# A change to a kernel

A Trainium2 kernel in Tile for eight cores. Each change is traced through the code before it is run; then its result is given, and at the end why.

## The inputs

From the reference program:

~~~python
kernel_name = 'mk_prb_d1_jaxref_r4_92c536'
~~~

The reference program's inputs, by name, type and shape, before any split over the cores:

~~~text
L0_attn_x: bfloat16 [4, 1024, 256]
L0_attn_W_qkv: bfloat16 [256, 768]
L0_attn_b_qkv: bfloat16 [768]
L0_attn_W_out: bfloat16 [256, 256]
L0_attn_b_out: bfloat16 [256]
L0_ffn_w_gate: bfloat16 [16, 256]
L0_ffn_w1_e: bfloat16 [16, 128, 256]
L0_ffn_w3_e: bfloat16 [16, 128, 256]
L0_ffn_w2_e: bfloat16 [16, 256, 128]
L0_ffn_w1_s: bfloat16 [256, 256]
L0_ffn_w3_s: bfloat16 [256, 256]
L0_ffn_w2_s: bfloat16 [256, 256]
~~~

## The kernel

This version passes the check below. Parts that the changes do not touch are left out, as marked.

~~~python
import contextlib
import numpy as np
import ml_dtypes
import concourse.bass as bass
import concourse.tile as tile
from concourse import mybir
AF = mybir.ActivationFunctionType
OP = mybir.AluOpType
BF = mybir.dt.bfloat16
F32 = mybir.dt.float32
I32 = mybir.dt.int32
AX = mybir.AxisListType
ET = mybir.EngineType
C0 = 54.0
BMAX = 128.0
MMAX = 10.0
# ... lines 17 to 19 left out
def _tables():
# ... lines 21 to 23 left out
    for gg in range(2):
        for j in range(4):
            for r in range(16):
                src = 16 * (4 * gg + j)
# ... lines 28 to 34 left out
    cf = np.zeros((128, 16), np.float32)
# ... lines 36 to 43 left out
    tb = np.zeros((128, 2, 1024), np.float32)
    for p in range(128):
        tb[p, 0] = cos[p % 8]
        tb[p, 1] = sin[p % 8]
    return cb.astype(bf), cf, tb.astype(bf)
def kernel(tc: tile.TileContext, ins: dict, outs: list) -> None:
# ... lines 50 to 61 left out
    with contextlib.ExitStack() as es:
        cp = es.enter_context(tc.sbuf_pool(name="const", bufs=1))
        wk = es.enter_context(tc.sbuf_pool(name="work", bufs=3))
        pp = es.enter_context(tc.psum_pool(name="ps", bufs=2))
        dp = es.enter_context(tc.tile_pool(name="dram", bufs=1, space=bass.MemoryType.DRAM))
        BUFS = {"s": 2, "g": 1, "u": 1, "a0": 1, "a1": 1}
        def ps(shape, dtype, tag, name):
            return pp.tile(shape, dtype, tag=tag, bufs=BUFS[tag], name=name)
        xt = cp.tile([128, 8, 256], BF, name="xt")
        cb = cp.tile([128, NCB], BF, name="cb")
        brow = cp.tile([6, 128], BF, name="brow")
        cf = cp.tile([128, 16], F32, name="cf")
        wn = cp.tile([128, 2, 768], BF, name="wn")
        tb = cp.tile([128, 2, 1024], BF, name="tb")
# ... lines 76 to 83 left out
        tq = cp.tile([128, 2, 512], BF, name="tq")
        xo = cp.tile([128, 4, 256], BF, name="xo")
        ones = cp.tile([128, 128], BF, name="ones")
        warm = cp.tile([128, 1], F32, name="warm")
        epst = cp.tile([128, 1], F32, name="epst")
        zb = cp.tile([128, 512], BF, name="zb")
# ... lines 90 to 95 stand in the diff
                eng.dma_start(out=xt[:, 2 * b : 2 * b + 2, :], in_=x2[b * 256 : (b + 1) * 256, :].rearrange("(t p) c -> p t c", p=128))
            nc.gpsimd.dma_start(out=cb[:], in_=cb_d[:, :])
            nc.gpsimd.dma_start(out=brow[:], in_=bqkv[:].rearrange("(o n) -> o n", n=128))
# ... lines 99 to 111 stand in the diff
            nc.gpsimd.dma_start(out=xo[:], in_=x2[bass.ds(own, 512), :].rearrange("(t p) c -> p t c", p=128))
            nc.sync.dma_start_transpose(out=xrT[:], in_=x2[bass.ds(own, 512), :])
            nc.sync.dma_start_transpose(out=wgT[:], in_=wg[:, :])
            nc.sync.dma_start_transpose(out=w1T[:, :, 2048:2304], in_=w1s[:, :])
            nc.sync.dma_start_transpose(out=w3T[:, :, 2048:2304], in_=w3s[:, :])
            nc.sync.dma_start_transpose(out=w2T[:, 16:18, :], in_=w2s[:, :])
            def swap(c0, c1):
                nc.sync.dma_start(out=wx[0:64, :, c0:c1], in_=w1T[64:128, :, c0:c1])
                nc.sync.dma_start(out=wx[64:128, :, c0:c1], in_=w3T[0:64, :, c0:c1])
# ... lines 121 to 130 left out
                    swap(q * 512 - 512, q * 512)
            swap(1536, 2048)
        ident = cb[:, 0:128]
        bm8 = cb[:, 640:648]
        def sel(gg, s):
            return cb[:, 128 + gg * 256 + s * 128 : 256 + gg * 256 + s * 128]
# ... lines 137 to 265 stand in the diff
                for i in range(12):
                    nc.tensor.matmul(pn[:, i, hg * 8 : hg * 8 + 8], lhsT=sq[hg][:, i * 128 : (i + 1) * 128], rhs=bm8, start=True, stop=True)
# ... lines 268 to 305 stand in the diff
            M = wk.tile([128, 4, 128], F32, name="M", bufs=1)
            nc.vector.memset(M[:], 0.0)
            for g in range(4):
                for j in range(4):
                    rs = slice(64 * (j // 2), 64 * (j // 2) + 64)
                    for qt in range(4):
                        sp = ps([128, 2, 512], F32, "s", "sp")
                        for hf in range(2):
                            nc.tensor.matmul(sp[:, hf, :], lhsT=Qz[rs, g, j % 2, qt * 128 : (qt + 1) * 128], rhs=Kf[rs, g, hf * 512 : (hf + 1) * 512], start=True, stop=True)
                        nc.vector.tensor_reduce(out=M[:, qt, 32 * j + 16 : 32 * j + 17], in_=sp[:].rearrange("p a b -> p (a b)"), axis=AX.X, op=OP.max)
                MT = ps([128, 512], F32, "g", "MT")
                for qt in range(4):
                    nc.tensor.transpose(MT[:, qt * 128 : (qt + 1) * 128], M[:, qt, :], idf[:])
                for jj in range(2):
                    nc.vector.scalar_tensor_tensor(out=Qz[:, g, jj, :], in0=MT[:], scalar=cf[:, 2 + jj : 3 + jj], in1=Qz[:, g, jj, :], op0=OP.mult, op1=OP.add)
        cbc = [cp.tile([128, 4, 2, 16, 32], BF, name=f"cbc{c}") for c in range(2)]
        def gate():
            pg = ps([128, 128], F32, "u", "pg")
            for i in range(4):
                for k in range(2):
# ... lines 326 to 331 stand in the diff
            yield
            ro = cp.tile([128, 4], F32, name="ro")
            nc.vector.tensor_copy(out=ro[:], in_=rstd[:, bass.ds(half * 4, 4)])
            yield
            pgs = cp.tile([128, 5, 16], F32, name="pgs")
            V.tensor_copy(out=pgs[:], in_=pg[:, 0:80].rearrange("p (t e) -> p t e", e=16))
            yield
            lg = cp.tile([128, 4, 16], F32, name="lg")
            V.tensor_tensor(out=lg[:], in0=pgs[:, 4:5, :].to_broadcast([128, 4, 16]), in1=mo[:, :, 0:1].to_broadcast([128, 4, 16]), op=OP.mult)
            yield
            V.tensor_tensor(out=lg[:], in0=pgs[:, 0:4, :], in1=lg[:], op=OP.subtract)
            yield
            V.tensor_tensor(out=lg[:], in0=lg[:], in1=ro[:].unsqueeze(2).to_broadcast([128, 4, 16]), op=OP.mult)
            yield
            nc.scalar.activation(out=lg[:], in_=lg[:], func=AF.Tanh, scale=0.5)
            sc = cp.tile([128, 4, 4, 4], F32, name="sc")
            scf = sc[:].rearrange("p t g e -> p (t g e)")
            V.tensor_scalar(out=scf, in0=lg[:].rearrange("p t e -> p (t e)"), scalar1=0.5, scalar2=0.5, op0=OP.mult, op1=OP.add)
            yield
# ... lines 351 to 353 left out
            V.tensor_tensor(out=hi[:], in0=s2[:, :, :, 0], in1=s2[:, :, :, 1], op=OP.max)
            yield
            V.tensor_tensor(out=lo[:], in0=s2[:, :, :, 0], in1=s2[:, :, :, 1], op=OP.min)
            yield
            V.tensor_tensor(out=lo[:], in0=hi[:], in1=lo[:], op=OP.add)
            yield
# ... lines 360 to 362 left out
            V.tensor_tensor(out=gt1[:], in0=lo[:, :, 0], in1=lo[:, :, 1], op=OP.max)
            yield
            V.tensor_tensor(out=gsf, in0=hi[:, :, 0], in1=hi[:, :, 1], op=OP.add)
            yield
            V.tensor_tensor(out=gsf, in0=gsf, in1=gt1[:], op=OP.max)
            yield
            rk = cp.tile([128, 4, 4], F32, name="rk")
            cmp_ = cp.tile([128, 4, 4], F32, name="cmp_")
            V.memset(rk[:], 0.0)
            yield
# ... lines 373 to 401 left out
            for i in range(4):
                V.match_replace(out=rep[:, i, :], in_to_replace=m8[:, i, :], in_values=mk[:, i, :], imm_value=-2.0)
                yield
            cw = cp.tile([128, 4, 16], F32, name="cw")
            V.scalar_tensor_tensor(out=cw[:], in0=rep[:], scalar=-2.0, in1=sc[:].rearrange("p t g e -> p t (g e)"), op0=OP.is_equal, op1=OP.mult)
            yield
            cw4 = cw[:].rearrange("p t (g e) -> p t g e", e=4)
            V.tensor_tensor(out=cw4, in0=cw4, in1=al[:].unsqueeze(3).to_broadcast([128, 4, 4, 4]), op=OP.mult)
            yield
            ws = cp.tile([128, 4], F32, name="ws")
            V.tensor_reduce(out=ws[:], in_=cw[:], axis=AX.X, op=OP.add)
            yield
            V.tensor_scalar(out=ws[:], in0=ws[:], scalar1=1e-6, scalar2=2.0, op0=OP.add, op1=OP.mult)
            yield
            V.reciprocal(out=ws[:], in_=ws[:])
            yield
            cwb = cp.tile([128, 4, 16], BF, name="cwb")
            V.tensor_tensor(out=cwb[:], in0=cw[:], in1=ws[:].unsqueeze(2).to_broadcast([128, 4, 16]), op=OP.mult)
            yield
            cT = cp.tile([128, 2, 32], BF, name="cT")
            V.transpose(out=cT[:].rearrange("p c k -> p (c k)"), in_=cwb[:].rearrange("p t e -> p (t e)"))
            yield
            cd = dp.tile([2, 128, 32], BF, name="cd")
            G.dma_start(out=cd[:].rearrange("c r k -> r c k"), in_=cT[:])
            for c in range(2):
                G.dma_start(
                    out=cbc[c][:].rearrange("p a t e k -> p (a t e k)"),
                    in_=cd[c].rearrange("r k -> (r k)").rearrange("(o n) -> o n", o=1).to_broadcast([128, 4096]),
                )
        gate_ops = gate()
        def adv(k):
            for _ in range(k):
# ... lines 434 to 447 stand in the diff
            for k in range(2):
                nc.vector.tensor_scalar(out=bvT[:, k, :], in0=ones[:], scalar1=bcol[:, 4 + k : 5 + k], scalar2=None, op0=OP.mult)
        def residual():
            pbo = ps([128, 256], F32, "u", "pbo")
            for k in range(2):
                nc.tensor.matmul(pbo[:], lhsT=bvT[:, k, :], rhs=wo[:, k, :], start=(k == 0), stop=False)
            nc.tensor.matmul(pbo[:], lhsT=ones[0:1, :], rhs=bor[0:1, :], start=False, stop=True)
            brd = cp.tile([128, 256], F32, name="brd")
            nc.scalar.copy(out=brd[:], in_=pbo[:])
            for i in range(4):
                nc.gpsimd.tensor_tensor(out=xres[:, i, :], in0=xo[:, i, :], in1=brd[:], op=OP.add)
        def gu_mm(gp, up, e, a, ts):
            for kk in range(4):
                for r, dst in ((0, gp), (1, up)):
                    src, w = (xoT, (w1T, w3T)[r]) if kk % 2 == r else (xs, wx)
                    rs = slice(64 * r, 64 * r + 64)
                    nc.tensor.matmul(dst[:, a, :], lhsT=w[rs, kk // 2, e * 128 : (e + 1) * 128], rhs=src[rs, kk // 2, ts], start=(kk == 0), stop=(kk == 3))
        def silu_u(gp, up, out_, shape, comb):
            uc = wk.tile(shape, BF, name="uc")
            if comb is None:
                nc.vector.tensor_scalar(out=uc[:], in0=up[:], scalar1=0.5, scalar2=None, op0=OP.mult)
            else:
                nc.vector.tensor_tensor(
                    out=uc[:].rearrange("p e (a k) -> p a e k", k=32), in0=up[:].rearrange("p e (a k) -> p a e k", k=32), in1=comb, op=OP.mult
                )
            t = wk.tile(shape, BF, name="t")
            nc.scalar.activation(out=t[:], in_=gp[:], func=AF.Tanh, scale=0.5)
            gc = wk.tile(shape, BF, name="gc")
            nc.vector.tensor_tensor(out=gc[:], in0=gp[:], in1=uc[:], op=OP.mult)
            nc.vector.scalar_tensor_tensor(out=out_, in0=t[:], scalar=1.0, in1=gc[:], op0=OP.add, op1=OP.mult)
        fresh = [True, True]
        ytile = [None]
        def y_mm(h, a, ts, e):
            for r in range(2):
                rs = slice(64 * r, 64 * r + 64)
                nc.tensor.matmul(acc[r][:, 0:256], lhsT=h[rs, a, ts], rhs=w2T[rs, e, :], start=fresh[r], stop=True, skip_group_check=True)
                fresh[r] = False
        hsh = [cp.tile([128, 2, 256], BF, name=f"hsh{c}") for c in range(2)]
        class Shared:
            def __init__(self, c):
                self.c = c
            def first(self):
                self.gp = ps([128, 2, 256], F32, "g", "gps")
                self.up = ps([128, 2, 256], F32, "u", "ups")
                gu_mm(self.gp, self.up, 16, 0, slice(self.c * 256, (self.c + 1) * 256))
            def second(self):
                gu_mm(self.gp, self.up, 17, 1, slice(self.c * 256, (self.c + 1) * 256))
# ... lines 495 to 498 left out
        class Group:
            def __init__(self, n):
                self.t, self.q = n // 4, n % 4
                self.ts = slice(self.t * 128, self.t * 128 + 128)
            def first(self):
                self.gp = ps([128, 4, 128], F32, "g", "gp")
                self.up = ps([128, 4, 128], F32, "u", "up")
                for a in range(2):
                    gu_mm(self.gp, self.up, 4 * self.q + a, a, self.ts)
            def second(self):
# ... lines 509 to 515 stand in the diff
                ytile[0] = self.t
                if self.q == 0:
                    for a in range(2):
                        y_mm(hsh[self.t // 2], a, slice((self.t % 2) * 128, (self.t % 2) * 128 + 128), 16 + a)
                for a in range(4):
                    y_mm(self.h, a, slice(0, 128), 4 * self.q + a)
# ... lines 522 to 524 left out
        on = [cp.tile([128, nq, 256], BF, name=f"on{c}") for c, (_, nq) in enumerate(chunks)]
        its = [(c, w, kt) for c, (_, nq) in enumerate(chunks) for w in range(2 * nq) for kt in range(8)]
        ptile = {}
        def scores(n):
            c, w, kt = its[n]
            q0, nq = chunks[c]
            ng = 2 // nq
            s = ps([128, 2, 512], F32, "s", "s")
            for i in range(ng):
                g = w * ng + i
                for r in range(2):
                    rs = slice(64 * r, 64 * r + 64)
                    nc.tensor.matmul(
                        s[:, r, i * 256 : i * 256 + 512 // ng], lhsT=Kf[rs, g, kt * 128 : (kt + 1) * 128],
# ... lines 539 to 546 stand in the diff
            c, w, kt = its[n]
            nq = chunks[c][1]
            p = ptile.pop(n)
            for b in range(8):
                if nq == 2:
                    head, slot = 4 * w + b // 2, b
                else:
                    slot = 4 * (b // 2 % 2) + 2 * (b // 4) + b % 2
                    head = 8 * w + slot
                o = 256 + slot * 17
                for r in range(2):
                    rs = slice(64 * r, 64 * r + 64)
                    nc.tensor.matmul(acc[r][:, o : o + 17], lhsT=p[rs, b * 128 : (b + 1) * 128], rhs=Va[rs, kt, head, :], start=fresh[r], stop=True, skip_group_check=True)
                    fresh[r] = False
            if kt == 7:
                last = n == 63
                pa = wk.tile([128, 392], F32, name="pa", bufs=2)
                lo = 0 if ytile[0] is not None and not last else 256
                nc.vector.tensor_copy(out=pa[:, lo:], in_=acc[0][:, lo:392])
                nc.vector.tensor_tensor(out=pa[:, lo:], in0=acc[1][:, lo:392], in1=pa[:, lo:], op=OP.add)
                po_ = pa[:, 256:392].rearrange("p (j q d) -> p j q d", j=8 // nq, q=nq)
                rl = wk.tile([128, 8 // nq, nq], F32, name="rl")
                nc.vector.reciprocal(out=rl[:], in_=po_[:, :, :, 16])
                wd = 128 // nq
                for q in range(nq):
                    nc.vector.tensor_tensor(
                        out=on[c][:, q, w * wd : (w + 1) * wd].rearrange("p (j d) -> p j d", d=16), in0=po_[:, :, q, 0:16],
                        in1=rl[:, :, q : q + 1].to_broadcast([128, 8 // nq, 16]), op=OP.mult,
                    )
                if ytile[0] is not None and not last:
                    yx = xres[:, ytile[0], :]
                    nc.gpsimd.tensor_tensor(out=yx, in0=pa[:, 0:256], in1=yx, op=OP.add)
                    ytile[0] = None
                fresh[:] = [True, True]
        oTs = [cp.tile([128, 2, nq, 128], BF, name=f"oT{c}") for c, (_, nq) in enumerate(chunks)]
        def out_t(c, ks, tag):
            nq = chunks[c][1]
            pt2 = ps([128, len(ks), nq, 128], BF, tag, "pt2")
            for i, k in enumerate(ks):
                for q in range(nq):
                    nc.tensor.transpose(pt2[:, i, q, :], on[c][:, q, k * 128 : (k + 1) * 128], ident)
            return pt2
        def out_c(c, ks, pt2):
            nc.vector.tensor_copy(out=oTs[c][:, ks[0] : ks[-1] + 1], in_=pt2[:])
        def out_mm(c, ks, po):
            for q in range(chunks[c][1]):
                for k in ks:
                    nc.tensor.matmul(po[:, q, :], lhsT=oTs[c][:, k, q, :], rhs=wo[:, k, :], start=(k == 0), stop=(k == 1))
        def out_add(c, po):
            q0, nq = chunks[c]
            nc.vector.tensor_tensor(out=mine[c][:], in0=po[:], in1=xres[:, q0 : q0 + nq, :], op=OP.add)
        def out_a(c):
            out_c(c, (0, 1), out_t(c, (0, 1), "u"))
        def out_b(c):
            po = ps([128, chunks[c][1], 256], F32, "u", "po")
            out_mm(c, (0, 1), po)
            out_add(c, po)
            send(c)
        def send(c):
            q0, nq = chunks[c]
            with tc.collective(replica_groups=[list(range(8))], shared_outs=[every[c][:]], sems=1) as cc:
                (recv,) = cc.sems
                inc = cc.remote_dma_broadcast_einops(every[c][:], mine[c][:].rearrange("p q f -> p (q f)"), remote_sem=recv, repeat="R p f -> S p R f")
                cc.wait_inc(recv, inc, acquire=[every[c][:]])
# ... lines 611 to 638 stand in the diff
            at.setdefault(start[m], []).append((gr.second, 1))
            at.setdefault(start[m], []).append((gr.act, 2))
            if ready[m] is not None:
                at.setdefault(ready[m], []).append((gr.third, 1))
# ... lines 643 to 680 stand in the diff
~~~

## The check

Each version is built for the chip and then run in the instruction-level simulator with its race detector on. The run must end, and the outputs must be finite and agree with the reference within bounds. A version can fail by a data race, a semaphore race, a deadlock, NaN or inf, wrong values, a read of memory that it has not written, or a refusal by the build. The simulator fills memory that was never written with NaN and refuses most reads of bytes that still belong to an earlier tile. Tile gives a tile its slot at its first write; tiles of one tag take their slots in the order in which the code first writes them, while other ready work may be reordered; a deadlock over slots is found when the kernel is built.

## Change 1, to the kernel above

~~~diff
--- before.py
+++ after.py
@@ -90,6 +90,23 @@
         w1f = w1e[:, :, :].rearrange("e f h -> (e f) h")
         w3f = w3e[:, :, :].rearrange("e f h -> (e f) h")
         w2f = w2e[:, :, :].rearrange("e h f -> (e h) f")
+        mv = cp.tile([128, 8, 2], F32, name="mv")
+        rstd = cp.tile([128, 8], F32, name="rstd")
+        nmr = cp.tile([128, 8], F32, name="nmr")
+        xn = cp.tile([128, 8, 256], BF, name="xn")
+        mhalf = cp.tile([128, 4], F32, name="mhalf")
+        def root(b):
+            sl = slice(4 * b, 4 * b + 4)
+            nc.vector.tensor_scalar(out=rstd[:, sl], in0=mv[:, sl, 1], scalar1=1e-5, scalar2=None, op0=OP.add)
+            nc.gpsimd.tensor_tensor(out=rstd[:, sl], in0=rstd[:, sl], in1=mhalf[:], op=OP.pow)
+        def norm(b, tiles):
+            sl = slice(4 * b, 4 * b + 4)
+            nc.vector.scalar_tensor_tensor(out=nmr[:, sl], in0=mv[:, sl, 0], scalar=-1.0, in1=rstd[:, sl], op0=OP.mult, op1=OP.mult)
+            for i in tiles:
+                nc.vector.tensor_scalar(
+                    out=xn[:, i, :], in0=xt[:, i, :], scalar1=rstd[:, i : i + 1], scalar2=nmr[:, i : i + 1],
+                    op0=OP.mult, op1=OP.add,
+                )
         with tc.manual_schedule(engines={ET.SP, ET.Activation, ET.Pool, ET.DVE}):
             for b in range(4):
                 eng = (nc.sync, nc.scalar)[b % 2]
@@ -99,13 +116,24 @@
             nc.scalar.dma_start(out=cf[:], in_=cf_d[:, :])
             nc.scalar.dma_start(out=wn[:], in_=wqkv[:, :].rearrange("(k p) n -> p k n", p=128))
             nc.scalar.dma_start(out=tb[:], in_=tb_d[:, :, :])
-            nc.vector.memset(epst[:], 1e-5)
+            nc.vector.memset(epst[:], 0.0)
+            nc.vector.memset(mhalf[:], -0.5)
             nc.vector.memset(zb[:], 0.0)
             nc.vector.memset(ones[:], 1.0)
-            nc.scalar.activation(out=warm[:], in_=epst[:], func=AF.Sqrt)
+            nc.scalar.activation(out=warm[:], in_=epst[:], func=AF.Tanh)
             pid = nc.partition_id()
             half = pid % 2
             own = half * 512
+            st = cp.tile([128, 8, 6], F32, name="st")
+            for i in range(8):
+                nc.vector.bn_stats(out=st[:, i, :], in_=xt[:, i, :])
+                if i > 0:
+                    nc.vector.bn_aggr(out=mv[:, i - 1, :], in_=st[:, i - 1, :])
+                if i == 4:
+                    root(0)
+                    norm(0, range(0, 4))
+            nc.vector.bn_aggr(out=mv[:, 7, :], in_=st[:, 7, :])
+            root(1)
             nc.gpsimd.dma_start(out=tq[:], in_=tb_d[:, :, bass.ds(own, 512)])
             nc.gpsimd.dma_start(out=wo[:], in_=wout[:, :].rearrange("(k p) n -> p k n", p=128))
             nc.gpsimd.dma_start(out=bor[:], in_=bout[:].rearrange("(o n) -> o n", o=1))
@@ -137,129 +165,65 @@
         acc = [ps([128, 512], F32, f"a{r}", f"acc{r}") for r in range(2)]
         for r in range(2):
             nc.tensor.matmul(acc[r][:], lhsT=zb[64 * r : 64 * r + 64, 0:128], rhs=zb[64 * r : 64 * r + 64, :], start=True, stop=True)
-        mv = cp.tile([128, 8, 2], F32, name="mv")
-        rstd = cp.tile([128, 8], F32, name="rstd")
-        nmr = cp.tile([128, 8], F32, name="nmr")
-        xn = cp.tile([128, 8, 256], BF, name="xn")
         xnT = cp.tile([128, 2, 1024], BF, name="xnT")
         bcol = cp.tile([128, 8], F32, name="bcol")
-        with tc.manual_schedule(engines={ET.PE, ET.Activation, ET.DVE}):
-            def warmup(k):
-                for i in range(k):
-                    nc.tensor.matmul(acc[i % 2][:], lhsT=zb[:, 0:128], rhs=zb[:], start=True, stop=True)
-            warmup(28)
-            pb = ps([128, 8], BF, "s", "pb")
-            nc.tensor.transpose(pb[:, 0:6], brow[:], ident[0:6, 0:6])
-            st = cp.tile([128, 8, 6], F32, name="st")
-            def stats(i):
-                nc.vector.bn_stats(out=st[:, i, :], in_=xt[:, i, :])
-            def aggr(i):
-                nc.vector.bn_aggr(out=mv[:, i, :], in_=st[:, i, :])
-            def root(b):
-                sl = slice(4 * b, 4 * b + 4)
-                nc.scalar.activation(out=rstd[:, sl], in_=mv[:, sl, 1], func=AF.Sqrt, bias=epst[:])
-            def norm(b):
-                sl = slice(4 * b, 4 * b + 4)
-                nc.vector.reciprocal(out=rstd[:, sl], in_=rstd[:, sl])
-                nc.vector.scalar_tensor_tensor(out=nmr[:, sl], in0=mv[:, sl, 0], scalar=-1.0, in1=rstd[:, sl], op0=OP.mult, op1=OP.mult)
-                for i in range(4 * b, 4 * b + 4):
-                    nc.vector.tensor_scalar(
-                        out=xn[:, i, :], in0=xt[:, i, :], scalar1=rstd[:, i : i + 1], scalar2=nmr[:, i : i + 1],
-                        op0=OP.mult, op1=OP.add,
-                    )
-            def tpose(b):
-                for k in range(2):
-                    pt = ps([128, 512], BF, "gu"[k], "pt")
-                    for i in range(4):
-                        nc.tensor.transpose(pt[:, i * 128 : (i + 1) * 128], xn[:, 4 * b + i, k * 128 : (k + 1) * 128], ident)
-                    if b == 1 and k == 0:
-                        nc.vector.tensor_copy(out=xnT[:, k, b * 512 : (b + 1) * 512], in_=pt[:])
-                    else:
-                        nc.scalar.copy(out=xnT[:, k, b * 512 : (b + 1) * 512], in_=pt[:])
-            for i in range(6):
-                stats(i)
-                if i > 0:
-                    aggr(i - 1)
-                if i == 4:
-                    root(0)
-            norm(0)
-            tpose(0)
-            warmup(4)
-            for i in range(6, 8):
-                stats(i)
-                aggr(i - 1)
-            aggr(7)
-            root(1)
-            nc.scalar.activation(out=warm[:], in_=rstd[:, 7:8], func=AF.Tanh)
-            norm(1)
-            nc.vector.tensor_copy(out=bcol[:, 0:6], in_=pb[:, 0:6])
-            tpose(1)
         xoT = cp.tile([128, 2, 512], BF, name="xoT")
-        nc.vector.tensor_copy(out=xoT[:], in_=xnT[:, :, bass.ds(own, 512)])
         xs = cp.tile([128, 2, 512], BF, name="xs")
-        nc.gpsimd.dma_start(out=xs[0:64], in_=xoT[64:128])
-        nc.gpsimd.dma_start(out=xs[64:128], in_=xoT[0:64])
+        def warmup(k):
+            for i in range(k):
+                nc.tensor.matmul(acc[i % 2][:], lhsT=zb[:, 0:128], rhs=zb[:], start=True, stop=True)
+        def tpose(b):
+            for k in range(2):
+                pt = ps([128, 512], BF, "gu"[k], "pt")
+                for i in range(4):
+                    nc.tensor.transpose(pt[:, i * 128 : (i + 1) * 128], xn[:, 4 * b + i, k * 128 : (k + 1) * 128], ident)
+                if b == 1 and k == 0:
+                    nc.vector.tensor_copy(out=xnT[:, k, b * 512 : (b + 1) * 512], in_=pt[:])
+                else:
+                    nc.scalar.copy(out=xnT[:, k, b * 512 : (b + 1) * 512], in_=pt[:])
         Qz = cp.tile([128, 4, 2, 512], BF, name="Qz")
         Kf = cp.tile([128, 4, 1024], BF, name="Kf")
         sq = [cp.tile([128, 1536], BF, name=f"sq{h}") for h in range(2)]
-        ksum = cp.tile([128, 4], F32, name="ksum")
+        ksum = cp.tile([128, 4, 2], F32, name="ksum")
         mq = cp.tile([16, 4], F32, name="mq")
-        krs, qrs = {}, {}
-        def prep_a(hg):
-            kqb = wk.tile([128, 1536], BF, name="kqb", bufs=2)
-            kb, qb = kqb[:, 512:1536], kqb[:, 0:512]
-            kr = wk.tile([128, 2, 1024], BF, name="kr", bufs=2)
-            pk = ps([128, 2, 512], F32, "s", "pk")
-            for hf in range(2):
-                for k in range(2):
-                    nc.tensor.matmul(pk[:, hf, :], lhsT=wn[:, k, 256 + hg * 128 : 384 + hg * 128], rhs=xnT[:, k, hf * 512 : (hf + 1) * 512], start=(k == 0), stop=(k == 1))
-            pq = ps([128, 512], F32, "gu"[hg], "pq")
+        kqb = [cp.tile([128, 1536], BF, name=f"kqb{h}") for h in range(2)]
+        kr = [cp.tile([128, 2, 1024], BF, name=f"kr{h}") for h in range(2)]
+        qr = [cp.tile([128, 2, 512], BF, name=f"qr{h}") for h in range(2)]
+        Qf = [cp.tile([128, 512], BF, name=f"Qf{g}") for g in range(4)]
+        def kproj(hg, hf, dst):
             for k in range(2):
-                nc.tensor.matmul(pq[:], lhsT=wn[:, k, hg * 128 : (hg + 1) * 128], rhs=xoT[:, k, :], start=(k == 0), stop=(k == 1))
-            step = 512 if hg == 0 else 1024
-            for c0 in range(0, 1024, step):
-                hs = slice(c0, c0 + step)
-                nc.scalar.activation(out=kb[:, hs], in_=pk[:].rearrange("p a b -> p (a b)")[:, hs], func=AF.Identity, bias=bcol[:, 2 + hg : 3 + hg])
-                nc.vector.tensor_tensor(out=kr[:, :, hs], in0=kb[:, hs].unsqueeze(1).to_broadcast([128, 2, step]), in1=tb[:, :, hs], op=OP.mult)
-            nc.scalar.activation(out=qb, in_=pq[:], func=AF.Identity, bias=bcol[:, hg : hg + 1])
-            adv(hg)
-            qr = wk.tile([128, 2, 512], BF, name="qr", bufs=2)
-            nc.vector.tensor_tensor(out=qr[:], in0=qb.unsqueeze(1).to_broadcast([128, 2, 512]), in1=tq[:], op=OP.mult)
-            krs[hg], qrs[hg] = kr, qr
-            def squares():
-                nc.gpsimd.tensor_tensor(out=sq[hg][:], in0=kqb[:], in1=kqb[:], op=OP.mult)
-            return squares
-        def prep_b(hg):
-            kr, qr = krs[hg], qrs[hg]
-            pks = [ps([128, 2, 512], F32, "s", "pk2") for gg in range(2)]
-            for hf in range(2):
-                hs = slice(hf * 512, (hf + 1) * 512)
-                for s in range(2):
-                    for gg in range(2):
-                        rs = slice(64 * gg, 64 * gg + 64)
-                        nc.tensor.matmul(pks[gg][:, hf, :], lhsT=sel(gg, s)[rs], rhs=kr[rs, s, hs], start=(s == 0), stop=(s == 1))
-            pqs = [ps([128, 512], F32, "gu"[gg], "pq2") for gg in range(2)]
+                nc.tensor.matmul(dst, lhsT=wn[:, k, 256 + hg * 128 : 384 + hg * 128], rhs=xnT[:, k, hf * 512 : (hf + 1) * 512], start=(k == 0), stop=(k == 1))
+        def qproj(hg, dst):
+            for k in range(2):
+                nc.tensor.matmul(dst, lhsT=wn[:, k, hg * 128 : (hg + 1) * 128], rhs=xoT[:, k, :], start=(k == 0), stop=(k == 1))
+        def kbias(hg, hf, src):
+            nc.scalar.activation(out=kqb[hg][:, 512 + hf * 512 : 1024 + hf * 512], in_=src, func=AF.Identity, bias=bcol[:, 2 + hg : 3 + hg])
+        def qbias(hg, cs, src):
+            nc.scalar.activation(out=kqb[hg][:, cs], in_=src[:, cs], func=AF.Identity, bias=bcol[:, hg : hg + 1])
+        def krope(hg, hf):
+            hs = slice(hf * 512, hf * 512 + 512)
+            nc.vector.tensor_tensor(out=kr[hg][:, :, hs], in0=kqb[hg][:, 512 + hf * 512 : 1024 + hf * 512].unsqueeze(1).to_broadcast([128, 2, 512]), in1=tb[:, :, hs], op=OP.mult)
+        def qrope(hg, cs):
+            nc.vector.tensor_tensor(out=qr[hg][:, :, cs], in0=kqb[hg][:, cs].unsqueeze(1).to_broadcast([128, 2, cs.stop - cs.start]), in1=tq[:, :, cs], op=OP.mult)
+        def ksel(hg, hf, dsts):
             for s in range(2):
                 for gg in range(2):
                     rs = slice(64 * gg, 64 * gg + 64)
-                    nc.tensor.matmul(pqs[gg][:], lhsT=sel(gg, s)[rs], rhs=qr[rs, s, :], start=(s == 0), stop=(s == 1))
-            for gg in range(2):
-                g = 2 * hg + gg
-                nc.scalar.activation(out=Kf[:, g, :], in_=pks[gg][:].rearrange("p a b -> p (a b)"), func=AF.Identity, bias=cf[:, 5:6], accum_out=ksum[:, g : g + 1])
-                Qf = wk.tile([128, 512], BF, name="Qf", bufs=2)
-                if gg == 0:
-                    nc.vector.tensor_scalar(out=Qf[:], in0=pqs[gg][:], scalar1=cf[:, 4:5], scalar2=None, op0=OP.add)
-                else:
-                    nc.scalar.activation(out=Qf[:], in_=pqs[gg][:], func=AF.Identity, bias=cf[:, 4:5])
-                if gg == 0:
-                    adv(3)
-                if g == 3:
-                    return lambda jj: mask(g, jj, Qf)
-                for jj in range(2):
-                    mask(g, jj, Qf)
-                    adv(3)
-        def mask(g, jj, Qf):
-            nc.vector.tensor_scalar(out=Qz[:, g, jj, :], in0=Qf[:], scalar1=cf[:, jj : jj + 1], scalar2=None, op0=OP.mult)
+                    nc.tensor.matmul(dsts[gg], lhsT=sel(gg, s)[rs], rhs=kr[hg][rs, s, hf * 512 : hf * 512 + 512], start=(s == 0), stop=(s == 1))
+        def qsel(hg, cs, dsts):
+            for s in range(2):
+                for gg in range(2):
+                    rs = slice(64 * gg, 64 * gg + 64)
+                    nc.tensor.matmul(dsts[gg][:, cs], lhsT=sel(gg, s)[rs], rhs=qr[hg][rs, s, cs], start=(s == 0), stop=(s == 1))
+        def kfin(g, hf, src):
+            nc.scalar.activation(out=Kf[:, g, hf * 512 : hf * 512 + 512], in_=src, func=AF.Identity, bias=cf[:, 5:6], accum_out=ksum[:, g, hf : hf + 1])
+        def qfin(g, cs, src):
+            nc.vector.tensor_scalar(out=Qf[g][:, cs], in0=src[:, cs], scalar1=cf[:, 4:5], scalar2=None, op0=OP.add)
+        def mask(g, cs):
+            for jj in range(2):
+                nc.vector.tensor_scalar(out=Qz[:, g, jj, cs], in0=Qf[g][:, cs], scalar1=cf[:, jj : jj + 1], scalar2=None, op0=OP.mult)
+        def squares(hg):
+            nc.gpsimd.tensor_tensor(out=sq[hg][:], in0=kqb[hg][:], in1=kqb[hg][:], op=OP.mult)
         def guard_a():
             pn = ps([128, 12, 16], F32, "g", "pn")
             for hg in range(2):
@@ -268,38 +232,30 @@
             mx = cp.tile([128, 2, 16], BF, name="mx")
             nc.vector.tensor_reduce(out=mx[:, 0, :], in_=pn[:, 0:4, :].rearrange("p t h -> p h t"), axis=AX.X, op=OP.max)
             nc.vector.tensor_reduce(out=mx[:, 1, :], in_=pn[:, 4:12, :].rearrange("p t h -> p h t"), axis=AX.X, op=OP.max)
-            adv(3)
-            pnt = ps([16, 2, 128], BF, "u", "pnt")
-            for s in range(2):
-                nc.tensor.transpose(pnt[:, s, :], mx[:, s, :], ident)
-            nc.vector.tensor_reduce(out=mq[:, 0:2], in_=pnt[:], axis=AX.X, op=OP.max)
-        def guard_b(last_mask):
             ks2 = cp.tile([128, 4], BF, name="ks2")
             kss = cp.tile([128, 4], F32, name="kss")
-            nc.vector.tensor_scalar(out=kss[:], in0=ksum[:], scalar1=BMAX / MMAX / 1024.0, scalar2=None, op0=OP.mult)
-            adv(1)
+            nc.vector.tensor_tensor(out=kss[:], in0=ksum[:, :, 0], in1=ksum[:, :, 1], op=OP.add)
+            nc.vector.tensor_scalar(out=kss[:], in0=kss[:], scalar1=BMAX / MMAX / 1024.0, scalar2=None, op0=OP.mult)
             nc.vector.tensor_tensor(out=ks2[:], in0=kss[:], in1=kss[:], op=OP.mult)
-            pkb = ps([16, 8], F32, "s", "pkb")
+            return mx, ks2
+        def guard_b(mx, ks2):
+            pnt = ps([16, 512], BF, "u", "pnt")
+            for s in range(2):
+                nc.tensor.transpose(pnt[:, s * 128 : s * 128 + 128], mx[:, s, :], ident)
+            pkb = ps([16, 8], F32, "g", "pkb")
             for g in range(4):
                 nc.tensor.matmul(pkb[:, 0:1], lhsT=cb[:, 648 + g * 16 : 664 + g * 16], rhs=ks2[:, g : g + 1], start=(g == 0), stop=(g == 3))
-            last_mask(0)
+            nc.vector.tensor_reduce(out=mq[:, 0:2], in_=pnt[:, 0:256].rearrange("p (s n) -> p s n", s=2), axis=AX.X, op=OP.max)
             nc.vector.tensor_tensor(out=mq[:, 2:3], in0=mq[:, 1:2], in1=pkb[:, 0:1], op=OP.max)
-            adv(1)
             nc.vector.tensor_tensor(out=mq[:, 3:4], in0=mq[:, 0:1], in1=mq[:, 2:3], op=OP.mult)
-            adv(1)
             fl = cp.tile([16, 1], BF, name="fl")
             nc.vector.tensor_scalar(out=fl[:], in0=mq[:, 3:4], scalar1=(4.0 * BMAX) ** 2, scalar2=None, op0=OP.is_lt)
-            vproj(range(2, 4))
-            pf = ps([1, 8], F32, "s", "pf")
+            return fl
+        fi = cp.tile([1, 1], I32, name="fi")
+        def guard_c(fl):
+            pf = ps([1, 8], F32, "u", "pf")
             nc.tensor.matmul(pf[:, 0:1], lhsT=fl[:], rhs=ones[0:16, 0:1], start=True, stop=True)
-            last_mask(1)
-            fi = cp.tile([1, 1], I32, name="fi")
             nc.vector.tensor_copy(out=fi[:], in_=pf[:, 0:1])
-            return fi
-        def fallback(fi):
-            good = nc.values_load(fi[0:1, 0:1], engines=[ET.PE, ET.DVE], min_val=0, max_val=16)
-            with tc.If(good < 16, preferred_fallthrough_block=False):
-                true_max()
         def true_max():
             idf = wk.tile([128, 128], F32, name="idf", bufs=1)
             nc.vector.tensor_copy(out=idf[:], in_=ident)
@@ -326,6 +282,7 @@
                     nc.tensor.matmul(pg[:, i * 16 : (i + 1) * 16], lhsT=xrT[:, k, i * 128 : (i + 1) * 128], rhs=wgT[:, k, :], start=(k == 0), stop=(k == 1))
             for k in range(2):
                 nc.tensor.matmul(pg[:, 64:80], lhsT=ones[:], rhs=wgT[:, k, :], start=(k == 0), stop=(k == 1))
+            yield
             V, G = nc.vector, nc.gpsimd
             mo = cp.tile([128, 4, 2], F32, name="mo")
             nc.vector.tensor_copy(out=mo[:], in_=mv[:, bass.ds(half * 4, 4), :])
@@ -434,14 +391,12 @@
                 next(gate_ops, None)
         Va = cp.tile([128, 8, 16, 17], BF, name="Va")
         nc.gpsimd.memset(Va[:, :, :, 16:17], 1.0)
-        def vproj(tiles):
-            for i in tiles:
-                pv_ = ps([128, 256], F32, "gu"[i % 2], "pv_")
+        def vproj(i, tag):
+            pv_ = ps([128, 2, 256], F32, tag, "pv_")
+            for a in range(2):
                 for k in range(2):
-                    nc.tensor.matmul(pv_[:], lhsT=xnT[:, k, i * 128 : (i + 1) * 128], rhs=wn[:, k, 512:768], start=(k == 0), stop=(k == 1))
-                dst = Va[:, i, :, 0:16]
-                src = pv_[:].rearrange("p (h d) -> p h d", d=16)
-                nc.scalar.copy(out=dst, in_=src)
+                    nc.tensor.matmul(pv_[:, a, :], lhsT=xnT[:, k, (i + a) * 128 : (i + a + 1) * 128], rhs=wn[:, k, 512:768], start=(k == 0), stop=(k == 1))
+            nc.vector.tensor_copy(out=Va[:, i : i + 2, :, 0:16], in_=pv_[:].rearrange("p a (h d) -> p a h d", d=16))
         xres = cp.tile([128, 4, 256], F32, name="xres")
         bvT = cp.tile([128, 2, 128], BF, name="bvT")
         def bvt():
@@ -509,7 +464,7 @@
                 for a in range(2, 4):
                     gu_mm(self.gp, self.up, 4 * self.q + a, a, self.ts)
             def act(self):
-                self.h = wk.tile([128, 4, 128], BF, name="h", bufs=5)
+                self.h = wk.tile([128, 4, 128], BF, name="h", bufs=8)
                 silu_u(self.gp, self.up, self.h[:], [128, 4, 128], cbc[self.t // 2][:, :, self.t % 2, 4 * self.q : 4 * self.q + 4, :])
             def third(self):
                 assert ytile[0] in (None, self.t)
@@ -539,8 +494,8 @@
                         rhs=Qz[rs, g, :, q0 * 128 : (q0 + nq) * 128], start=True, stop=True,
                     )
             return s
-        def exps(n, s):
-            p = wk.tile([128, 1024], BF, name="p", bufs=6)
+        def exps(n, s, p=None):
+            p = wk.tile([128, 1024], BF, name="p", bufs=6) if p is None else p
             nc.scalar.activation(out=p[:], in_=s[:].rearrange("p a b -> p (a b)"), func=AF.Exp, scale=0.25)
             ptile[n] = p
         def pvs(n):
@@ -611,28 +566,48 @@
             ov = out[:, :, :].rearrange("b t f -> (b t) f").rearrange("(r q p) f -> p r q f", r=8, q=4)
             for q in range(nq):
                 nc.sync.dma_start(out=ov[:, :, q0 + q, :], in_=every[c][:, :, q * 256 : (q + 1) * 256])
-        with tc.manual_schedule(engines={ET.PE, ET.DVE}):
-            sq0 = prep_a(0)
-            adv(3)
-            sq0()
-            sq1 = prep_a(1)
-            adv(2)
-            sq1()
-            bvt()
+        C0s, C1s, ALL = slice(0, 256), slice(256, 512), slice(0, 512)
+        with tc.manual_schedule(engines={ET.PE, ET.Activation, ET.DVE}):
+            warmup(10)
+            pb = ps([128, 8], BF, "s", "pb")
+            nc.tensor.transpose(pb[:, 0:6], brow[:], ident[0:6, 0:6])
+            tpose(0)
+            warmup(3)
+            pk = ps([128, 2, 512], F32, "s", "pk")
+            kproj(0, 0, pk[:, 0, :])
+            nc.vector.tensor_copy(out=bcol[:, 0:6], in_=pb[:, 0:6])
+            norm(1, range(4, 8))
+            kbias(0, 0, pk[:, 0, :])
             warmup(2)
-            prep_b(0)
-            warmup(2)
-            last_mask = prep_b(1)
-            guard_a()
-            vproj(range(0, 2))
-            fi = guard_b(last_mask)
-            vproj(range(4, 8))
-            residual()
-            adv(100)
-        fallback(fi)
+            tpose(1)
+            krope(0, 0)
+            nc.vector.tensor_copy(out=xoT[:], in_=xnT[:, :, bass.ds(own, 512)])
+            kproj(0, 1, pk[:, 1, :])
+            kbias(0, 1, pk[:, 1, :])
+            pq = ps([128, 512], F32, "g", "pq")
+            qproj(0, pq[:])
+            qbias(0, C0s, pq)
+            krope(0, 1)
+            qrope(0, C0s)
+            qbias(0, C1s, pq)
+            nc.gpsimd.dma_start(out=xs[0:64], in_=xoT[64:128])
+            nc.gpsimd.dma_start(out=xs[64:128], in_=xoT[0:64])
+            squares(0)
+            adv(1)
+            pk0 = ps([128, 2, 512], F32, "s", "pk0")
+            for hf in range(2):
+                ksel(0, hf, [pk0[:, hf, :], acc[hf][:]])
+            kfin(0, 0, pk0[:, 0, :])
+            pqs = [ps([128, 512], F32, "gu"[gg], "pqs") for gg in range(2)]
+            qsel(0, C0s, pqs)
+            kfin(0, 1, pk0[:, 1, :])
+            qfin(0, C0s, pqs[0])
+            mask(0, C0s)
+            qrope(0, C1s)
+            qsel(0, C1s, pqs)
         groups = [Shared(0), Shared(1)] + [Group(n) for n in range(16)]
-        start = [1 + int(m * 3.25) + (m >= 13) for m in range(18)]
-        ready = [None, None, 13, 15, 19, 22, 26, 28, 31, 35, 42, 43, 45, 50, 58, 59, 60, 62]
+        start = [10 + int(m * 2.8) for m in range(18)]
+        ready = [None, None, 18, 21, 23, 27, 34, 35, 36, 38, 42, 44, 46, 50, 58, 59, 60, 61]
         at = {}
         for m, gr in enumerate(groups):
             at.setdefault(start[m], []).append((gr.first, 1))
@@ -643,38 +618,117 @@
             if m in (3, 9, 13):
                 f = lambda c={3: 0, 9: 1, 13: 2}[m], gr=gr: nc.gpsimd.tensor_copy(out=every[c][:, 0, 0:4], in_=gr.h[:, 0, 0:4])
                 at[ready[m]].append((f, 1))
-        at.setdefault(43, []).append((lambda: out_a(0), 3))
-        at.setdefault(46, []).append((lambda: out_b(0), 3))
-        at.setdefault(53, []).append((lambda: out_a(1), 3))
-        at.setdefault(59, []).append((lambda: out_b(1), 3))
+        def later(n, f, ph=3):
+            at.setdefault(n, []).append((f, ph))
+        later(42, lambda: out_a(0))
+        later(45, lambda: out_b(0))
+        later(51, lambda: out_a(1))
+        later(59, lambda: out_b(1))
+        def q_rest():
+            qfin(0, C1s, pqs[0])
+            qfin(1, ALL, pqs[1])
+            adv(2)
+            mask(0, C1s)
+            mask(1, ALL)
+            adv(2)
+        def k1_in():
+            for hf in range(2):
+                kfin(1, hf, acc[hf][:])
+        def v_in(i):
+            vproj(i, "g")
+            vproj(i + 2, "u")
+            adv(2)
+        def k_in():
+            for hf in range(2):
+                t = ps([128, 512], F32, "gu"[hf], "pk")
+                kproj(1, hf, t[:])
+                kbias(1, hf, t[:])
+                adv(2)
+                krope(1, hf)
+        def q_in():
+            t = ps([128, 512], F32, "g", "pq")
+            qproj(1, t[:])
+            qbias(1, ALL, t)
+            adv(4)
+            qrope(1, ALL)
+            squares(1)
+        def k_sel(hf):
+            ts = [ps([128, 512], F32, "gu"[gg], "pks") for gg in range(2)]
+            ksel(1, hf, [t[:] for t in ts])
+            for gg in range(2):
+                kfin(2 + gg, hf, ts[gg][:])
+            adv(5)
+        def q_sel():
+            ts = [ps([128, 512], F32, "gu"[gg], "pqs") for gg in range(2)]
+            qsel(1, ALL, ts)
+            for gg in range(2):
+                qfin(2 + gg, ALL, ts[gg])
+                adv(2)
+            for gg in range(2):
+                mask(2 + gg, ALL)
+                adv(2)
+        later(0, k1_in, 1)
+        later(0, lambda: v_in(0))
+        later(1, q_rest, 0)
+        later(1, lambda: v_in(4))
+        later(2, k_in)
+        later(3, q_in)
+        later(4, lambda: k_sel(0))
+        later(5, lambda: k_sel(1))
+        later(6, q_sel)
+        later(7, lambda: (bvt(), residual(), adv(100)))
+        gd = []
+        later(8, lambda: gd.append(guard_a()))
+        later(9, lambda: gd.append(guard_b(*gd[0])))
+        later(9, lambda: guard_c(gd[1]))
+        def step(n, sn):
+            fs = at.get(n, [])
+            end, late = n > 0 and n % 8 == 0, n % 8 == 1
+            if end:
+                if n == 64:
+                    out_c(2, (0,), out_t(2, (0,), "g"))
+                    po2.append(ps([128, 1, 256], F32, "u", "po"))
+                    out_mm(2, (0,), po2[0])
+                pvs(n - 1)
+            if n + 1 < 64 and sn is None:
+                sn = scores(n + 1)
+            for ph in range(4):
+                for f, k in fs:
+                    if k == ph:
+                        f()
+                if ph == 0 and n >= 1 and not late and not end:
+                    pvs(n - 1)
+                if ph == 1 and n + 1 < 64:
+                    exps(n + 1, sn)
+            if late and n >= 1:
+                pvs(n - 1)
+        def fallback(w):
+            keep = dict(ptile)
+            assert sorted(keep) == [w - 2, w - 1]
+            good = nc.values_load(fi[0:1, 0:1], engines=[ET.PE, ET.Activation, ET.DVE], min_val=0, max_val=16)
+            with tc.If(good < 16, preferred_fallthrough_block=False):
+                true_max()
+                fresh[:] = [True, True]
+                for n in range(w):
+                    exps(n, scores(n), keep.get(n))
+                    if n not in keep:
+                        pvs(n)
+            ptile.update(keep)
+        W = 15
+        po2 = []
+        with tc.manual_schedule(engines={ET.PE, ET.Activation, ET.DVE}):
+            exps(0, scores(0))
+            for n in range(W):
+                step(n, None)
+        fallback(W + 1)
         with tc.manual_schedule(engines={ET.PE, ET.Activation}):
-            exps(0, scores(0))
-            for n in range(65):
-                fs = at.get(n, [])
-                end, late = n > 0 and n % 8 == 0, n % 8 == 1
-                if end:
-                    if n == 64:
-                        out_c(2, (0,), out_t(2, (0,), "g"))
-                        po2 = ps([128, 1, 256], F32, "u", "po")
-                        out_mm(2, (0,), po2)
-                    pvs(n - 1)
-                if n + 1 < 64:
-                    sn = scores(n + 1)
-                for ph in range(4):
-                    for f, k in fs:
-                        if k == ph:
-                            f()
-                    if ph == 0 and n >= 1 and not late and not end:
-                        pvs(n - 1)
-                    if ph == 1 and n + 1 < 64:
-                        exps(n + 1, sn)
-                if late and n >= 1:
-                    pvs(n - 1)
+            for n in range(W, 65):
+                step(n, None)
             pt2 = out_t(2, (1,), "g")
             yx = xres[:, 3, :]
             nc.vector.tensor_tensor(out=yx, in0=acc[0][:, 0:256], in1=yx, op=OP.add)
             out_c(2, (1,), pt2)
             nc.vector.tensor_tensor(out=yx, in0=acc[1][:, 0:256], in1=yx, op=OP.add)
-            out_mm(2, (1,), po2)
-            out_add(2, po2)
+            out_mm(2, (1,), po2[0])
+            out_add(2, po2[0])
             send(2)
~~~

### Trace

1. Hunks in order.
 - Hunk 1: `mv`, `rstd`, `nmr`, `xn`, `root`, `norm` move up and `mhalf` is added; `root` becomes a DVE add and a Pool `OP.pow`.
 - Hunk 2: `epst` becomes 0.0, the warm activation becomes Tanh, and bn_stats/bn_aggr move into the first manual block.
 - Hunk 3: prep_a/prep_b become small helpers (`kproj`, `ksel`, `kfin`, `qsel`, `qfin`, `mask`); `kqb`, `kr`, `qr`, `Qf` become const tiles; `ksum` is [128,4,2].
 - Hunk 4: the guard is split into a, b, c, with PSUM tags g and u.
 - Hunk 5: a `yield` after the `pg` matmuls.
 - Hunk 6: `vproj(i, tag)` makes a [128,2,256] F32 tile, one bank.
 - Hunks 7 and 8: `h` gets 8 buffers; `exps` takes an optional `p`.
 - Hunk 9: a new prologue and new `start` and `ready` lists.
 - Hunk 10: `later` entries, `step`, and a fallback that replays 16 iterations.

2. Statistics. At i=4, `bn_aggr` has covered tiles 0 to 3, so `root(0)` reads written `mv[:, 0:4]`. After the loop aggr covers 0 to 6, the last line does 7, then `root(1)`. `mhalf` is memset to -0.5 before the Pool reads it. The value is (var + 1e-5)^-0.5, which `norm` uses without the old reciprocal. Operands are F32 in SBUF, so Pool touches no PSUM. The Trainium skill does not say whether pow is offered there; nothing printed refuses it.

3. `epst` is 0.0: is the epsilon lost? `scalar1=1e-5` in `root` adds it, and tanh(0) is finite.

4. PSUM budget: `BUFS = {"s": 2, "g": 1, "u": 1, "a0": 1, "a1": 1}`. Each s tile [128,2,512] F32 takes 2 banks, so 4 + 1 + 1 + 1 + 1 = 8 banks. The tags g and u have exactly one slot each, so each new g or u tile must wait until every accessor of the previous one has finished.

5. Prologue on g and u. `tpose(0)` and `tpose(1)` use g and u, each evacuated directly by ScalarE or DVE. `pq` takes g; its readers are `qbias(0, C0s, pq)` and `qbias(0, C1s, pq)`, both before `pqs`. Then `adv(1)` runs the gate generator for the first time: `pg = ps([128, 128], F32, "u", "pg")`, the matmuls, and now the added `yield`. So `pg` holds the only u slot.

6. Who frees `pg`? Its reader is `V.tensor_copy(out=pgs[:], in_=pg[:, 0:80]...)`. Counting `next` calls: first the matmuls, second the `mo` copy, third the `ro` copy, fourth the `pgs` copy. After `adv(1)` only the first has been issued.

7. What asks for u next? `pqs = [ps([128, 512], F32, "gu"[gg], "pqs") for gg in range(2)]` puts `pqs[1]` on u. `qsel(0, C0s, pqs)` emits on PE: s=0 to `pqs[0]`, s=0 to `pqs[1]`, s=1 to `pqs[0]`, s=1 to `pqs[1]`. The second of these is the first write of `pqs[1]`, and needs the slot of `pg`.

8. Can the `pgs` copy come earlier? The block is `manual_schedule(engines={ET.PE, ET.Activation, ET.DVE})`, so DVE keeps the written order. After `adv(1)` DVE has `qfin(0, C0s, pqs[0])`, which reads the sum closed by the third matmul of step 7. That matmul follows the waiting second one on PE. The remaining gate steps are emitted later: `adv(2)` in `v_in(0)` gives calls two and three, and the first `adv(2)` in `q_rest` gives the fourth. The cycle is: PE waits for the release of `pg`; the release waits for the `pgs` copy on DVE; that copy stands behind `qfin(0, C0s, pqs[0])`; that waits for PE.

9. Would free reordering break the cycle? If DVE were free to pull the `mo`, `ro` and `pgs` copies forward, it would resolve, since those need only `mv`, `rstd` and the pg matmuls. The manual schedule names DVE, so that freedom is absent in this block and in the one holding steps 0 to 14.

10. A second look at the same slots, for step 0. `later(0, lambda: v_in(0))` has phase 3, while `later(1, q_rest, 0)` is one step later. `v_in(0)` calls `vproj(0, "g")`, whose tile needs g. That slot is held by `pqs[0]`, whose last reader is `qfin(0, C1s, pqs[0])` inside `q_rest`. In DVE order the `Va` copy of `vproj(0, "g")` precedes that `qfin`. So PE waits for g, the `Va` copy waits for PE, and the `qfin` that frees g waits behind the `Va` copy. This is a cycle of its own, likewise for `vproj(2, "u")` against `qfin(1, ALL, pqs[1])`.

11. `acc` as scratch: `ksel` writes `acc[0]` and `acc[1]`; `k1_in` reads them in step 0, phase 1. The first `pvs(0)` runs at the end of step 1 (late). With `fresh` True its matmul clears the bank's bits, which the Trainium skill's PSUM page says leaves other columns to be overwritten on their next write. That is sound.

12. Scores: n=0 reads `Qz[.., 0, :, 0:256]`, written by `mask(0, C0s)`, and `Kf[.., 0, 0:128]`, written by `kfin(0, 0, ..)`. n=8 reads g=1, masked in step 1; n=16 reads g=2, filled by step 6. All are written first.

13. Fallback at `W + 1` = 16. Step 14 issues `pvs(13)` and `exps(15)`, so `ptile` holds 14 and 15 and the assert holds. The replay runs `pvs` for 0 to 13 and leaves `fresh` False with acc holding 8 to 13, the same state as the straight path. Group starts are 10, 12, 15, so no g or u tile is open there. Two of six p slots stay held; the other four serve the replay if slots come from a free pool.

14. Weighing. The u cycle of steps 7 and 8 needs only program order and a single slot, and is certain; the g cycle of step 10 comes after it. Value and memory suspicions closed, and pow on Pool is the one unsettled legality point. The forecast is that slot allocation finds a wait cycle at build, first between `pg` and `pqs[1]`.

Verdict before the run: it deadlocks (chance of passing: 5 in 100).

### Result

The version deadlocked.

~~~text
concourse.bass_interp.DeadlockException: Deadlock detected!
Tile pqs_346 (needed by I-348, InstMatmult from kernel.py::217) is waiting for a slot of tag 'u' of pool 'ps' (bufs=1); all of that tag's slots are held by pg_324.
If the tiles on a line above must be live at the same time, raise bufs= for their tag or give some of them another tag.
Core 0, ins I-349, InstMatmult from kernel.py::217 deadlocked waiting for instruction I-348, InstMatmult from kernel.py::217 to start in instruction I-349
Core 0, ins I-350, InstMatmult from kernel.py::217 deadlocked waiting for instruction I-349, InstMatmult from kernel.py::217 to start in instruction I-350
Core 0, ins I-352, InstTensorScalarPtr from kernel.py::221 deadlocked waiting for instruction I-349, InstMatmult from kernel.py::217 to complete in instruction I-352
Core 0, ins I-353, InstTensorScalarPtr from kernel.py::224 deadlocked waiting for instruction I-352, InstTensorScalarPtr from kernel.py::221 to complete in instruction I-353
Core 0, ins I-354, InstTensorScalarPtr from kernel.py::224 deadlocked waiting for instruction I-352, InstTensorScalarPtr from kernel.py::221 to complete in instruction I-354
Core 0, ins I-354, InstTensorScalarPtr from kernel.py::224 deadlocked waiting for instruction I-353, InstTensorScalarPtr from kernel.py::224 to start in instruction I-354
Core 0, ins I-355, InstTensorTensor from kernel.py::207 deadlocked waiting for instruction I-354, InstTensorScalarPtr from kernel.py::224 to start in instruction I-355
Core 0, ins I-356, InstMatmult from kernel.py::217 deadlocked waiting for instruction I-355, InstTensorTensor from kernel.py::207 to complete in instruction I-356
Core 0, ins I-356, InstMatmult from kernel.py::217 deadlocked waiting
~~~

## Trying a fix

Steps 7 and 8 hold: `pqs_346`, wanted by I-348, waits for the u slot of `pg_324`, and I-352 is the DVE `qfin` ahead of the `pgs` copy. Three more gate calls must precede `pqs`. Step 10's g cycle needs `q_rest` before `v_in(0)`. The message is cut.

~~~diff
--- before.py
+++ after.py
@@ -599,4 +599,5 @@
                 ksel(0, hf, [pk0[:, hf, :], acc[hf][:]])
             kfin(0, 0, pk0[:, 0, :])
+            adv(3)
             pqs = [ps([128, 512], F32, "gu"[gg], "pqs") for gg in range(2)]
             qsel(0, C0s, pqs)
@@ -670,5 +671,5 @@
         later(0, k1_in, 1)
         later(0, lambda: v_in(0))
-        later(1, q_rest, 0)
+        later(0, q_rest, 0)
         later(1, lambda: v_in(4))
         later(2, k_in)
~~~

Calls two to four put the `mo`, `ro` and `pgs` copies ahead of the first `qfin`, so `pg` frees u. Phase 0 of step 0 now reads both `pqs` tiles before `v_in(0)` asks for g and u. Later g and u tiles each have their last reader written before the next request. The risks left are a fault that the deadlock hid: `OP.pow` on Pool, or the fallback's replay inside the `If`. Chance of passing: 80 in 100.

The patched version passed the check.

The run confirms both reorderings together, each hunk untested alone and the patched version not run on a chip. The patch cures the order. It gives up a little freedom: three gate copies now precede the first `qfin` on DVE, and `q_rest` runs a step earlier. "Three more gate calls must precede `pqs`" is stricter than the rule: what must hold is that the `pgs` copy stands before `qfin(0, C0s, pqs[0])` on DVE. The count of three holds only with the added `yield` kept; without it two suffice. The claim above on later g and u tiles rests, for `Shared`, on left-out lines.

## Why change 1 failed

The rule that decides the case comes from the section on the check: a tile takes its slot at its first write, so on a single-slot tag the last reader of the earlier tile must not stand behind work that needs the later one. Before the change, one call held the `pg` matmuls and the `mo` copy, so the prologue's `adv(3)` reached the `pgs` copy before `prep_a(1)` asked for u. The change leaves only `adv(1)` before `pqs`, which falls short of the `pgs` copy with or without the added `yield`.

On a chip. The build stops while the instructions are being ordered, so no program exists and nothing reaches a chip.

The trace in hindsight. The forecast was right. Steps 6 to 8 decided it and hold. Step 10's second cycle was in the failing code too; the patched version removes it by moving `q_rest` before `v_in(0)`. That it would have stopped the build alone is not run. Step 13 rests on a guess about free p slots, hedged with "if". The patched version keeps the printed `OP.pow` and replay lines, and the check accepts them, which settles step 14's doubt about `OP.pow` for the check; whether the run took the replay's arm is not shown.

To carry over. When a generator's steps are interleaved by count into a manual schedule, and a `yield`, a count or the place of a call changes between a PSUM tile's write and its last reader, recount the calls and check that this reader does not stand, in a fixed engine order, behind work that needs the next tile of that single-slot tag.
